# A change to a kernel

A Trainium2 kernel in raw Bass. Each change is traced through the code before it is run; then its result is given, and at the end why.

## The inputs

From the reference program:

~~~python
kernel_name = 'mk_flamingo_gated_d2_seqx_r8_ba0e2f'
~~~

The reference program's inputs, by name, type and shape:

~~~text
x: float32 [8, 56, 128]
ctx_1024: float32 [8, 1500, 128]
g_xattn: float32 [2]
g_ffn: float32 [2]
L0_ffn_w_q: float32 [128, 1024]
L0_ffn_keys: float32 [8, 32, 2, 64]
L0_ffn_w_down: float32 [8192, 128]
L0_ffn_w_up: float32 [8192, 128]
L1_xattn_Wq: float32 [128, 128]
L1_xattn_bq: float32 [128]
L1_xattn_Wk: float32 [128, 128]
L1_xattn_bk: float32 [128]
L1_xattn_Wv: float32 [128, 128]
L1_xattn_bv: float32 [128]
L1_xattn_Wo: float32 [128, 128]
L1_xattn_bo: float32 [128]
L1_ffn_W_router: float32 [128, 8]
L1_ffn_b_router: float32 [8]
L1_ffn_W1: float32 [8, 128, 512]
L1_ffn_b1: float32 [8, 512]
L1_ffn_W2: float32 [8, 512, 128]
L1_ffn_b2: float32 [8, 128]
~~~

## The kernel

This version passes the check below. Parts that the changes do not touch are left out, as marked.

~~~python
from contextlib import ExitStack
import concourse.bass as bass
from concourse import mybir
ALU = mybir.AluOpType
ACT = mybir.ActivationFunctionType
AX_X = mybir.AxisListType.X
F32 = mybir.dt.float32
BF16 = mybir.dt.bfloat16
F16 = mybir.dt.float16
I32 = mybir.dt.int32
U32 = mybir.dt.uint32
P = 128
BIG = 1.0e20
EPS = 1.0e-5
def view(ap, dims, offset=0):
    return bass.AP(tensor=ap.tensor, offset=ap.offset + offset, ap=[list(ap.ap[0])] + dims)
def build_gated_layers(nc, x_T, ctx_T, ctx_nat, g_xattn, g_ffn, weights, fold_w, w_tab, W1, W2, out):
    NB, NJ, D = out.shape
    NI = ctx_T.shape[1] // NB
    TOK = NB * NJ
    LB = P // NB
    C = 100
    NS = NI // C
    assert NS * C == NI and NS < LB and D == P
    BS = LB * (NJ + NS - 2)
    assert NI <= 2048
    STEPS = NJ + NS - 1
    PADJ = NS - 1
    JW = NJ + PADJ
    SLOT = C + 1
    OFF = float(NS * SLOT + 1)
    NEVER = 4096.0
    assert 2 * LB * SLOT - OFF <= 2048
    PIECE = 500
    NPIECE = NI // PIECE
    SPP = PIECE // C
    PAIRS = NB // 2
    UN = NPIECE * PAIRS
    J64 = P // 2
    SQ_RING, D_RING = 3, 3
    TB = 5
    NTB = STEPS // TB
    assert NTB * TB == STEPS
    KRING = 4
    STORES = 8
    VALUE_BANKS = (0, 1, 4, 5, 6, 7)
    EARLY_VALUES = 16
    DT_STEPS = PIECE // C
    NHK, NK = 8, 32
    FOLD = fold_w.shape[1] // 3 * 2
    NH = 16
    DH = D // NH
    HQ = NH * NJ
    NCH = -(-NI // P)
    VT, VTW = NH // 2, 2 * DH + 1
    VW = VT * VTW
    UNITS = NH // 2 * NPIECE
    PRODUCTS = ((0, 0), (1, 0), (2, 0), (0, 2), (0, 1), (1, 1))
    NPR = len(PRODUCTS) * 2 * DH
    KPIECE = 375
    KPB = NI // KPIECE
    NKP = NB * KPB
    KBANKS = (4, 5, 6, 7)
    KEYS_OF_CHUNK = [0, 1] + 7 * [3] + 5 * [2]
    KEY_STEPS = [range(sum(KEYS_OF_CHUNK[:k]), sum(KEYS_OF_CHUNK[:k + 1])) for k in range(NTB)]
    assert KPIECE * KPB == NI and KRING == len(KBANKS) and NKP == sum(KEYS_OF_CHUNK)
    MAXROW_AT = 10
    LEAD = 4
    DUE = [min(3 * (g + 1), 2 * (g + 1) + LEAD, (NB - 1) * UNITS) for g in range(NB * NCH)]
    assert all(DUE[b * NCH + MAXROW_AT - 1] >= (b + 1) * UNITS for b in range(NB - 1))
    NE, F = W1.shape[0], W1.shape[2]
    FC = F // P
    TT = TOK // 4
    CUT = 3 * TT
    LN_COLS = ((0, TOK),) + 3 * ((0, CUT), (CUT, TOK))
    LN_BANK = (0, 0, 7, 0, 3, 0, 3)
    PAIR_COLS = ((0, 2 * NJ), (2 * NJ, TOK))
    CODES = [(k * TB, TB) for k in range(NTB - 1)] + [(STEPS - TB, TB - 1), (STEPS - 1, 1)]
    NCODES = len(CODES)
    TILES = (range(3), range(3, 4))
    assert CUT % NJ == 0
    with ExitStack() as ctx:
        def sb(name, shape, dt=F32):
            return ctx.enter_context(nc.sbuf_tensor(name, shape, dt))
        def sem(name):
            return ctx.enter_context(nc.semaphore(name))
        banks = ctx.enter_context(nc.psum_tensor("banks", [P, 8, 512], F32))
        ps = [banks[:, i, :] for i in range(8)]
        ctxT = sb("ctxT", [P, NB * NI])
        N_DIST, N_NAT, N_JUMP, N_R = NB * BS + P, 4 * NS * D, NJ * C, (STEPS + 1) * SLOT
# ... lines 91 to 95 left out
        N_B = TB * C
        NVALS = NCH * NB * VW + 32
# ... lines 98 to 100 left out
        KQW = -(-3 * KPIECE // 2)
# ... lines 102 to 106 left out
        NW = NS * D
# ... lines 108 to 114 left out
        R = arena[:, o_R:]
        mring = work[:, 0:2 * N_B]
        dts = work[:, 2 * N_B:4 * N_B]
# ... lines 118 to 125 left out
        def later(rows, n, dt=F32):
            nonlocal taken
            words = n if dt == F32 else -(-n // 2)
            ap = work[0:rows, taken:taken + words]
            taken += words
            assert taken <= 10 * N_B + TB * SLOT
            return ap if dt == F32 else ap.bitcast(dt)
# ... lines 133 to 141 left out
        ident = sb("ident", [P, P])
        wts = sb("wts", [P, weights.shape[1]])
        at = 0
        def weight(n):
            nonlocal at
            at += n
            return wts[:, at - n:at]
# ... lines 149 to 153 left out
        key_parts = nc.dram_tensor("key_parts", (NB, 3, P, NI), BF16, kind="Internal").ap()
        G = 2 * DH
# ... lines 156 to 170 left out
        ZW = STEPS + 1
        zt = mring[:, 0:NB * ZW].rearrange("p (b j) -> p b j", b=NB)
        hit_at = mring[:, NB * ZW:NB * ZW + 2 * SLOT]
        EB = work[0:C, 6 * N_B:6 * N_B + NB * ZW // 2].bitcast(F16).rearrange("c (b j) -> c b j", b=NB)
        assert NB * ZW + 2 * SLOT <= 2 * N_B and NB * ZW <= 2 * N_B
        EDGES = NJ + 1
# ... lines 177 to 184 left out
        U = work[:, 8 * N_B:8 * N_B + NB // 2 * D].rearrange("p (t d) -> p t d", d=D)
# ... lines 186 to 202 left out
        SUM_BANK = (6, 7, 5, 4)
# ... lines 204 to 219 left out
        KPW = NH // 2 * NI // 2
        kp_words = [ctxT[:, 0:KPW], ctxT[:, KPW:2 * KPW], arena[:, o_kp:o_kp + KPW]]
        KP = [w.bitcast(BF16).rearrange("p (m i) -> p m i", m=NH // 2) for w in kp_words]
        assert o_kp + 4 * NHK * 2 * D <= o_R + N_R and KPW <= 4 * NHK * 2 * D
        QP = arena[:, o_att + 2 * HQ:o_att + 6 * HQ].bitcast(BF16).rearrange(
# ... lines 225 to 227 left out
        QS = later(P, 3 * 2 * TOK, BF16).rearrange("p (x n) -> p x n", x=3)
# ... lines 229 to 233 left out
        both = arena[:, o_att + 6 * HQ:o_att + 6 * HQ + 8 * NJ]
# ... lines 235 to 241 left out
        OAB = QS.rearrange("p x n -> p (x n)").bitcast(F32)[:, 0:2 * TOK].rearrange("p (a n) -> p a n", a=2)
# ... lines 243 to 281 left out
        s_turn = sem("distances_turned")
        s_dot = sem("dots_ready")
        s_d2 = sem("squared_distances_ready")
        s_dist = sem("distances_ready")
        s_dt = sem("distances_by_lane")
        s_dtc = sem("distances_by_lane_copied")
        s_scan = sem("column_scanned")
# ... lines 289 to 376 left out
        def piece(a, u):
            n, g = u // PAIRS, u % PAIRS
            return a.rearrange("p (b i) -> p b i", b=NB)[:, 2 * g:2 * g + 2, n * PIECE:(n + 1) * PIECE]
        def rises_of(k):
            o = N_B - C if k == NCODES - 1 else 0
            return rises[:, o:o + CODES[k][1] * C]
        def left_of(k):
            return left_last[:, :] if k == NCODES - 1 else left[k % 2][:, 0:CODES[k][1] * C]
# ... lines 385 to 392 left out
            def store_keys(n):
                sp.wait_ge(s_kx[2], n + 1)
                i = n % KPB * KPIECE
                sp.dma_start(key_parts[n // KPB, :, :, i:i + KPIECE].rearrange("x p i -> p x i"),
                             kq[n % STORES]).then_inc(s_kd[n % STORES], 16)
# ... lines 398 to 409 left out
            def load_key_parts(b):
                for c, (kx, _) in enumerate(PRODUCTS):
                    if b < 2 and c >= 2:
                        sp.wait_ge(s_kpl[b][c % 2], 16 * (c // 2))
                    sp.dma_start(KP[b % 3][c:NPR:len(PRODUCTS), :, :],
                                 key_parts[b, kx].rearrange("(m r) i -> r m i", r=2 * DH)
                                 ).then_inc(s_kpl[b % 3][c % 2], 16)
# ... lines 417 to 434 left out
        def _(pool):
            n = 0
            def done(ins):
                nonlocal n
                n += 1
                ins.then_inc(s_pool, 1)
            done(nc.gpsimd.memset(ident[:, :], 0.0))
            done(nc.gpsimd.iota(pidx[:, :], [[1, 1]], base=0, channel_multiplier=1))
            done(nc.gpsimd.memset(first[:, :], 0.0))
# ... lines 444 to 446 left out
            done(nc.gpsimd.iota(rowc2[:, :], [[2 * SLOT, NS]], base=2 - int(OFF), channel_multiplier=2,
                                allow_small_or_imprecise_dtypes=True))
            pool.wait_ge(s_pool, n)
            done(nc.gpsimd.affine_select(out=ident[:, :], in_=ident[:, :], compare_op=ALU.not_equal, fill=1.0,
                                         base=0, pattern=[[-1, P]], channel_multiplier=1))
            done(nc.gpsimd.affine_select(out=first[:, :], in_=first[:, :], compare_op=ALU.not_equal, fill=1.0,
                                         base=0, pattern=[[-LB, NB]], channel_multiplier=1))
            bv_ = blk[:, :].rearrange("p (b s) -> p b s", s=LB)
            done(nc.gpsimd.affine_select(out=bv_, in_=bv_, compare_op=ALU.is_ge, fill=0.0,
                                         base=0, pattern=[[-LB, NB], [0, LB]], channel_multiplier=1))
            pool.wait_ge(s_pool, n)
            nc.gpsimd.affine_select(out=bv_, in_=bv_, compare_op=ALU.is_ge, fill=0.0,
                                    base=LB - 1, pattern=[[LB, NB], [0, LB]], channel_multiplier=-1
                                    ).then_inc(s_const, 1)
            s_t = s_tabs
            done2 = lambda ins: ins.then_inc(s_t, 1)
            pool.wait_ge(s_lane32, 1)
            done2(nc.gpsimd.tensor_scalar(mk[:, 0:1], l32[:, :], float(DH), None, ALU.is_lt))
            done2(nc.gpsimd.tensor_scalar(mk2[:, :], l32[:, :], float(2 * DH), None, ALU.is_lt))
            pool.wait_ge(s_t, 2)
            done2(nc.gpsimd.tensor_tensor(mk[:, 1:2], mk2[:, :], mk[:, 0:1], ALU.subtract))
            done2(nc.gpsimd.tensor_scalar(mku[:, :], mk2[:, :], -1.0, 1.0, ALU.mult, ALU.add))
            pool.wait_ge(s_dt, NTB)
            for r in range(STORES):
                pool.wait_ge(s_kd[r], 16 * len(range(r, NKP, STORES)))
            vt = vals[:, 0:NCH * NB * VW].rearrange("p (c g w) -> p c g w", g=VT, w=VTW)
            nc.gpsimd.memset(vt[:, :, :, 2 * DH], 1.0).then_inc(s_vz, 1)
            nc.gpsimd.memset(vals[:, NCH * NB * VW:], 0.0).then_inc(s_vz, 1)
            nc.gpsimd.memset(vt[:, NCH - 1::NCH, 0, 0:32 - VTW], 0.0).then_inc(s_vz, 1)
            pool.wait_ge(s_hit, 1)
            nc.gpsimd.memset(U, 0.0).then_inc(s_laid, 1)
            nc.gpsimd.tensor_copy(rows16x, rowc2[:, :].unsqueeze(2).broadcast_to([C, NS, EDGES])).then_inc(s_laid, 1)
            pool.wait_ge(s_ebc, 2)
            done2(nc.gpsimd.iota(kiota, [[0, 2 * NHK], [1, NK]], base=-NK, channel_multiplier=0,
                                 allow_small_or_imprecise_dtypes=True))
            for t in range(4):
                pool.wait_ge(s_idx, t + 1)
                for h in range(NHK):
                    c = t * NHK + h
                    nc.gpsimd.indirect_dma_start(
                        out=gath[:, t, h, :], out_offset=None, in_=w_tab[:, :],
                        in_offset=bass.IndirectOffsetOnAxis(ap=idx[:, c:c + 1], axis=0)).then_inc(s_gath[t], 16)
            pool.wait_ge(s_t, 5)
            done2(nc.gpsimd.memset(QP[NPR:P, :, :, :], 0.0))
            pool.wait_ge(s_t, 6)
            done2(nc.gpsimd.memset(sel, 0.0))
            done2(nc.gpsimd.memset(identb, 0.0))
            pool.wait_ge(s_t, 8)
            selv = sel.rearrange("p (t m) -> p t m", m=32)
            done2(nc.gpsimd.affine_select(out=selv, in_=selv, compare_op=ALU.not_equal, fill=1.0, base=-2 * DH,
                                          pattern=[[-32, 4], [0, 32]], channel_multiplier=1))
            done2(nc.gpsimd.affine_select(out=identb, in_=identb, compare_op=ALU.not_equal, fill=1.0, base=0,
                                          pattern=[[-1, P]], channel_multiplier=1))
            pool.wait_ge(s_t, 10)
            pool.wait_ge(s_ex, NB // 2)
            nc.gpsimd.memset(ctxT[NPR:P, 0:2 * KPW], 1.0 + 0x3F80 / 2.0 ** 23).then_inc(s_one, 1)
            pool.wait_ge(s_otok, 4)
            pool.wait_ge(s_one, 1)
            nc.gpsimd.memset(kp_words[2][NPR:P, :], 1.0 + 0x3F80 / 2.0 ** 23).then_inc(s_one, 1)
            pool.wait_ge(s_one, 2)
            nc.gpsimd.iota(eiota[:, :, :], [[0, 4], [1, NE]], base=-NE, channel_multiplier=0,
                           allow_small_or_imprecise_dtypes=True).then_inc(s_et, 1)
            nc.gpsimd.memset(sele, 0.0).then_inc(s_et, 1)
            for part in range(3):
                pool.wait_ge(s_et, 2 + part)
                nc.gpsimd.affine_select(out=sele, in_=sele, compare_op=ALU.not_equal, fill=1.0, base=-part * NE,
                                        pattern=[[-1, NE], [0, P]], channel_multiplier=1).then_inc(s_et, 1)
            pool.wait_ge(s_t, 10)
            steps = 0
            def step(ins):
                nonlocal steps
                steps += 1
                ins.then_inc(s_nst, 1)
                pool.wait_ge(s_nst, steps)
            half = lambda i: nd[:, i, :]
            for b in range(NB - 1):
                pool.wait_ge(s_dnc, b + 1)
                step(nc.gpsimd.tensor_tensor(
                    masked[:, :].rearrange("p (x m q) -> p x m q", m=2, q=NJ),
# ... lines 526 to 530 left out
                nc.gpsimd.tensor_tensor(half(1), half(1), mku[:, 0:1].broadcast_to([P, 2 * NJ]), ALU.add
                                        ).then_inc(s_ndm, 1)
                pool.wait_ge(s_rcp, b + 1)
                step(nc.gpsimd.tensor_tensor(half(0), half(0), half(1), ALU.mult))
                nc.gpsimd.tensor_tensor(OAB[:, :, b * NJ:(b + 1) * NJ], half(0).rearrange("p (a q) -> p a q", a=2),
# ... lines 536 to 538 left out
        def _(act):
# ... lines 540 to 543 left out
            def squares(u):
                act.wait_ge(s_ctx[u], 16)
                if u >= SQ_RING:
                    act.wait_ge(s_dot, u - SQ_RING + 1)
                nc.scalar.activation(sqT[:, u % SQ_RING, :, :], piece(ctxT, u), ACT.Square).then_inc(s_sq, 1)
            def dist_of(u):
                n, g = u // PAIRS, u % PAIRS
                act.wait_ge(s_turn, u + 1)
                nc.scalar.activation(view(dist[:, :], [[JW, SPP], [BS, 2], [1, NJ]], 2 * g * BS + n * SPP * JW + PADJ),
                                     view(ps[2 + 4 * (u % 2)][0:C, :], [[P, SPP], [J64, 2], [1, NJ]]), ACT.Sqrt
                                     ).then_inc(s_dist, 1)
            squares(0)
            act.wait_ge(s_mw, 1)
            for i, (lo, hi) in enumerate(PAIR_COLS):
                act.wait_ge(s_var, i + 1)
                nc.scalar.activation(rstd[:, lo:hi], ps[i][:, lo:hi], ACT.Sqrt, bias=epsc[:, 0:1]).then_inc(s_std, 1)
            squares(1)
            squares(2)
            def lane_distances(q):
                act.wait_ge(s_dt, q + 1)
                if q >= 2:
                    act.wait_ge(s_scan, DT_STEPS * (q - 1))
                nc.scalar.activation(dts[:, (q % 2) * PIECE:(q % 2 + 1) * PIECE], ps[q % 2][:, 0:PIECE],
                                     ACT.Copy).then_inc(s_dtc, 1)
            def key_step(n):
                if n < NKP:
                    act.wait_ge(s_kp, n + 1)
                    if n >= STORES:
                        act.wait_ge(s_kd[n % STORES], 16 * (n // STORES))
                    nc.scalar.activation(kq[n % STORES][:, 0, :], ps[KBANKS[n % KRING]][:, 0:KPIECE], ACT.Identity,
                                         bias=cols[:, 1:2]).then_inc(s_kx[0], 1)
                for x in (1, 2):
                    m = n - x
                    if 0 <= m < NKP:
                        act.wait_ge(s_kr[x - 1], m + 1)
                        nc.scalar.activation(kq[m % STORES][:, x, :], ps[KBANKS[m % KRING]][:, 0:KPIECE], ACT.Identity,
                                             bias=cols[:, 1:2]).then_inc(s_kx[x], 1)
            def rise_signs(k):
                act.wait_ge(s_rise, k + 1)
                if k >= 1:
                    act.wait_ge(s_nv, min(k, NTB - 1))
                nc.scalar.activation(rises_of(k), rise[k % 2][:, 0:CODES[k][1] * C], ACT.Sign).then_inc(s_sgn, 1)
            for u in range(UN):
                if u % PAIRS == 1 and u > 1:
                    lane_distances(u // PAIRS - 1)
                dist_of(u)
                if u + SQ_RING < UN:
                    squares(u + SQ_RING)
            lane_distances(2)
            rise_signs(0)
            act.wait_ge(s_w, 16)
            key_step(0)
            lane_distances(3)
            for k in range(2, NTB):
                for i in KEY_STEPS[k]:
                    key_step(i)
                    if i == KEY_STEPS[k][0]:
                        rise_signs(k - 1)
                if k + 2 < NTB:
                    lane_distances(k + 2)
            rise_signs(NTB - 1)
            rise_signs(NTB)
            for n in range(NKP, NKP + 2):
                key_step(n)
# ... lines 608 to 611 left out
            for n in range(NCH // 4 * NB):
                b, i = n // (NCH // 4), n % (NCH // 4)
                act.wait_ge(s_vp, n + 1)
                tail = NI - (NCH - 1) * P if i == NCH // 4 - 1 else P
                for r, c0, c1 in ((P, 0, 4),) if tail == P else ((P, 0, 3), (tail, 3, 4)):
                    dst = vals[0:r, (b * NCH + 4 * i + c0) * VW:(b * NCH + 4 * i + c1) * VW].rearrange(
                        "p (c g w) -> p c g w", g=VT, w=VTW)
# ... lines 619 to 623 left out
            def path_sums(g):
                act.wait_ge(s_ex, g + 1)
                for par in range(2):
                    nc.scalar.activation(U[64 * par:64 * par + NJ, g, :], ps[SUM_BANK[g]][64 * par:64 * par + NJ, 0:D],
                                         ACT.Copy).then_inc(s_u, 1)
            for step in range(2):
                act.wait_ge(s_fold, step + 1)
                nc.scalar.activation(fold[:, :], ps[3], ACT.Copy).then_inc(s_fold_sb, 1)
            for g in range(NB // 2):
                path_sums(g)
            def deviation(k):
                lo, hi = LN_COLS[k]
                act.wait_ge(s_var, k)
                nc.scalar.activation(rstd[:, lo:hi], ps[LN_BANK[k]][:, lo:hi], ACT.Sqrt, bias=epsc[:, 0:1]
                                     ).then_inc(s_std, 1)
            for part, tiles in enumerate(TILES):
                act.wait_ge(s_xnk, part + 1)
                t0, t1 = tiles[0], tiles[-1] + 1
                nc.scalar.activation(x_tok[:, t0:t1, :], ps[4 + part][0:TT, t0 * D:t1 * D].rearrange(
                    "p (t d) -> p t d", d=D), ACT.Copy).then_inc(s_xnc, 1)
            act.wait_ge(s_sq2, 1)
            nc.scalar.activation(ssq[:, :], ssq[:, :], ACT.Sqrt, bias=epsc[0:TT, 0:1], scale=1.0 / D
                                 ).then_inc(s_dtok, 1)
            def gelu(t):
                if t == 0:
                    act.wait_ge(s_rtok, 1)
                act.wait_ge(s_hcol, t + 1)
                nc.scalar.activation(hcol[:, t, :], hcol[:, t, :], ACT.Gelu, scale=rtok[:, t:t + 1]
                                     ).then_inc(s_gelu, 1)
# ... lines 653 to 656 left out
            def maxima_rows(b):
                act.wait_ge(s_nmt, b + 1)
                nc.scalar.activation(QP[NPR:NPR + 3, :, b, :], maxrows[b % 2], ACT.Copy).then_inc(s_nmc, 1)
            def head_sums(b):
                act.wait_ge(s_pv, NCH * (b + 1))
                if b >= 1:
                    act.wait_ge(s_ob, b)
                nc.scalar.activation(Osb.rearrange("p a m q -> p (a m q)"), ps[6 + b % 2][:, 0:4 * NJ], ACT.Copy
                                     ).then_inc(s_oc, 1)
            def denominators(b):
                act.wait_ge(s_den, b + 1)
                nc.scalar.activation(both[:, 4 * NJ:8 * NJ], ps[6 + b % 2][:, 256:256 + 4 * NJ], ACT.Copy
                                     ).then_inc(s_dnc, 1)
            def query_rows(half, m, bank):
                act.wait_ge(s_ql, half * NH // 2 + m + 1)
                nc.scalar.activation(QP[0:NPR, m, half * NB // 2:(half + 1) * NB // 2, :],
                                     ps[bank][0:NPR, 0:TOK].rearrange("p (b n) -> p b n", n=2 * NJ), ACT.Copy
                                     ).then_inc(s_qpa, 1)
# ... lines 675 to 701 left out
            def hidden(i):
                act.wait_ge(s_h, i + 1)
                if i >= 4:
                    act.wait_ge(s_yu, i - 3)
                nc.scalar.activation(hT[:, i % 4, :], ps[5 + i % 2][:, 0:TOK], ACT.Relu, bias=b1s[:, i:i + 1]
                                     ).then_inc(s_hc, 1)
# ... lines 708 to 713 left out
            act.wait_ge(s_wtT, 1)
            nc.scalar.activation(wT, ps[2].bitcast(BF16)[0:3 * NE, 0:TOK], ACT.Copy).then_inc(s_wtc, 1)
            for e in range(NE):
                if e + 1 < NE:
                    hidden(FC * (e + 1))
                act.wait_ge(s_wb, e + 1)
                if e >= 2:
                    act.wait_ge(s_yc, e - 1)
                nc.scalar.activation(wBs[:, e % 2, :], ps[3 + e % 2][:, 0:TOK], ACT.Copy).then_inc(s_wbc, 1)
                if e + 1 < NE:
                    for i in range(1, FC):
# ... lines 725 to 729 left out
        def _(ve):
            n = 0
            def link(ins):
                nonlocal n
                n += 1
                ins.then_inc(s_dve, 1)
                ve.wait_ge(s_dve, n)
# ... lines 737 to 766 left out
            def centre(k):
                lo, hi = LN_COLS[k]
                ve.wait_ge(s_mean, k)
                link(nc.vector.tensor_tensor(xc[:, lo:hi], xT[:, lo:hi], ps[LN_BANK[k]][:, lo:hi], ALU.subtract))
                nc.vector.tensor_tensor(xsq[:, lo:hi], xc[:, lo:hi], xc[:, lo:hi], ALU.mult).then_inc(s_cen, 1)
            def scale(k):
                lo, hi = LN_COLS[k]
                ve.wait_ge(s_std, k)
                link(nc.vector.reciprocal(rstd[:, lo:hi], rstd[:, lo:hi]))
                nc.vector.tensor_tensor(xnT[:, lo:hi], xc[:, lo:hi], rstd[:, lo:hi], ALU.mult).then_inc(s_xn, 1)
# ... lines 777 to 796 left out
            ve.wait_ge(s_bb, 1)
            nc.vector.tensor_copy(bbc[:, :], ps[7][:, 0:PAIRS]).then_inc(s_bbe, 1)
            ve.wait_ge(s_bbe, 1)
            def d2_of(u):
                ve.wait_ge(s_dot, u + 1)
                if u >= D_RING:
                    ve.wait_ge(s_turn, u - D_RING + 1)
                g = u % PAIRS
                nc.vector.tensor_scalar(sd[:, u % D_RING, :], ps[4 + u % 2][:, 0:PIECE], bbc[:, g:g + 1], 0.0,
                                        ALU.add, ALU.max).then_inc(s_d2, 1)
# ... lines 807 to 809 left out
                def add_alignment(part):
                    t0, t1 = TILES[part][0], TILES[part][-1] + 1
                    ve.wait_ge(s_uT, part + 1)
                    x4 = xT[:, :].rearrange("p (t a j) -> p t a j", a=2, j=NJ)[:, t0:t1, :, :]
                    nc.vector.scalar_tensor_tensor(
                        out=x4, in0=ps[(3, 6)[part]][:, :].rearrange("p (t a j) -> p t a j", a=2, j=64)[
                            :, t0:t1, :, 0:NJ], scalar=gt[:, 0:1], in1=x4, op0=ALU.mult, op1=ALU.add
                        ).then_inc(s_xr, 1)
                    ve.wait_ge(s_xr, part + 1)
# ... lines 819 to 859 left out
                def down(t):
                    ve.wait_ge(s_gath[t], 16 * NHK)
                    link(nc.vector.tensor_tensor(pr, gath[:, t, :, 0:D], x_tok[:, t, :].unsqueeze(1).broadcast_to(
                        [TT, NHK, D]), ALU.mult))
                    nc.vector.tensor_reduce(hcol[:, t, :], pr, AX_X, ALU.add).then_inc(s_hcol, 1)
                    ve.wait_ge(s_hcol, t + 1)
                def up(t):
                    ve.wait_ge(s_gelu, t + 1)
                    link(nc.vector.tensor_tensor(hcol[:, t, :], hcol[:, t, :], score[:, t, :], ALU.mult))
                    link(nc.vector.tensor_tensor(pr, gath[:, t, :, D:], hcol[:, t, :].unsqueeze(2).broadcast_to(
                        [TT, NHK, D]), ALU.mult))
                    nc.vector.tensor_reduce(x_tok[:, t, :], view(prod[0:TT, :], [[1, D], [D, NHK]]), AX_X, ALU.add
                                            ).then_inc(s_otok, 1)
                    ve.wait_ge(s_otok, t + 1)
                def add_memory(part):
                    lo, hi = LN_COLS[3 + part]
                    ve.wait_ge(s_oT, part + 1)
                    nc.vector.scalar_tensor_tensor(out=xT[:, lo:hi], in0=ps[(1, 6)[part]][:, lo:hi], scalar=gt[:, 2:3],
                                                   in1=xT[:, lo:hi], op0=ALU.mult, op1=ALU.add).then_inc(s_xr, 1)
                    ve.wait_ge(s_xr, 3 + part)
# ... lines 880 to 909 left out
                def reduce_scores(b, u):
                    k = b * UNITS + u
                    ve.wait_ge(s_s1, k + 1)
                    nc.vector.tensor_reduce(mx3[:, b % 2, u // NPIECE, u % NPIECE:u % NPIECE + 1],
                                            ps[k % 2][0:2 * NJ, 0:PIECE], AX_X, ALU.max
                                            ).then_inc(s_mx, 1)
                def reduce_pair(m):
                    ve.wait_ge(s_s1, NPIECE * (m + 1))
                    b0 = NPIECE * (m % 2)
                    nc.vector.tensor_reduce(mx3[:, 0, m, :], banks[0:2 * NJ, b0:b0 + NPIECE, 0:PIECE], AX_X,
                                            ALU.max).then_inc(s_mx, NPIECE)
# ... lines 921 to 937 left out
                def invert(b):
                    ve.wait_ge(s_ndm, b + 1)
                    nc.vector.reciprocal(nd[:, 1, :], nd[:, 1, :]).then_inc(s_rcp, 1)
# ... lines 941 to 962 left out
                def chained(ins):
                    nonlocal n
                    n += 1
                    ins.then_inc(s_dve, 1)
# ... lines 967 to 980 left out
                def add_attention(part):
                    lo, hi = LN_COLS[5 + part]
                    ve.wait_ge(s_wo, part + 1)
                    link(nc.vector.tensor_scalar(xc[:, lo:hi], ps[1][:, lo:hi], cols[:, 2:3], None, ALU.add))
                    nc.vector.scalar_tensor_tensor(out=xT[:, lo:hi], in0=xc[:, lo:hi], scalar=gt[:, 1:2],
                                                   in1=xT[:, lo:hi], op0=ALU.mult, op1=ALU.add).then_inc(s_xr, 1)
                    ve.wait_ge(s_xr, 5 + part)
# ... lines 988 to 999 left out
            def expert_layer():
# ... lines 1001 to 1030 left out
                for e in range(NE):
                    ve.wait_ge(s_yu, FC * (e + 1))
                    ve.wait_ge(s_wbc, e + 1)
                    dst = xsq if e == 0 else xc
                    ins = nc.vector.scalar_tensor_tensor(
                        out=dst[:, :], in0=ps[7 if e % 2 else 0][:, 0:TOK], scalar=b2s[:, e:e + 1],
                        in1=wBs[:, e % 2, :], op0=ALU.add, op1=ALU.mult)
                    ins.then_inc(s_yc, 1)
# ... lines 1039 to 1043 left out
            shift = [LB - 1] + list(range(LB - 1)) + [2 * LB - 1] + list(range(LB, 2 * LB - 1))
            three = lambda a: a.rearrange("p (t c) -> p t c", c=C)
            def jump_inputs(k):
                t, n = CODES[k]
                nc.vector.tensor_tensor(three(left_of(k)), R_slot(t, n, 1, C), R_slot(t, n, 0, C), ALU.is_lt)
                nc.vector.tensor_tensor(three(rise[k % 2][:, 0:n * C]), R_slot(t + 1, n, 0, C),
                                        three(mring[:, t % (2 * TB) * C:(t % (2 * TB) + n) * C]), ALU.subtract
                                        ).then_inc(s_rise, 1)
            def rows_not_left(k):
                n = CODES[k][1]
                ve.wait_ge(s_sgn, k + 1)
                nc.vector.tensor_tensor(never[k % 2][:, 0:n * C], rises_of(k), left_of(k), ALU.is_lt
                                        ).then_inc(s_nv, 1)
            def jump_targets(k):
                t, n = CODES[k]
                ve.wait_ge(s_code, k + 1)
                nc.vector.tensor_tensor_scan(where[:, t * SLOT:(t + n) * SLOT], gate[:, 0:n * SLOT],
                                             ps[3 - k % 2][:, 0:n * SLOT], 0.0, ALU.add, ALU.max).then_inc(s_carry, 1)
            D2_AT = {1: (6,), 3: (7,), 5: (8, 9), 7: (10,), 8: (11,)}
            for t in range(STEPS):
                for u in D2_AT.get(t, ()):
                    d2_of(u)
                m = mring[:, (t % (2 * TB)) * C:(t % (2 * TB) + 1) * C]
                if t >= 1:
                    ve.wait_ge(s_scan, t)
                nc.vector.tensor_tensor(m, R_slot(t, 1, 1, C), R_slot(t, 1, 0, C), ALU.min)
                link(nc.vector.stream_shuffle(R_slot(t + 1, 1, 0, 1), R_slot(t, 1, C, 1), shift))
                if t % DT_STEPS == 0:
                    ve.wait_ge(s_dtc, t // DT_STEPS + 1)
                d = dts[:, (t % (2 * DT_STEPS)) * C:(t % (2 * DT_STEPS) + 1) * C]
                nc.vector.tensor_tensor_scan(view(R, [[1, C]], (t + 1) * SLOT + 1), m, d,
                                             R[:, (t + 1) * SLOT:(t + 1) * SLOT + 1], ALU.min, ALU.add
                                             ).then_inc(s_scan, 1)
                if t % TB == 0 and t >= 2 * TB:
                    rows_not_left(t // TB - 2)
                if t % TB == 1 and t >= TB:
                    jump_inputs(t // TB - 1)
                if t == STEPS - 2:
                    rows_not_left(NTB - 2)
                    ve.wait_ge(s_scan, t + 1)
                    ve.wait_ge(s_code, NTB - 2)
                    jump_inputs(NTB - 1)
                if t % TB == 4 and t >= 2 * TB:
                    jump_targets(t // TB - 2)
            ve.wait_ge(s_scan, STEPS)
            rows_not_left(NTB - 1)
            jump_inputs(NTB)
            jump_targets(NTB - 2)
            rows_not_left(NTB)
            jump_targets(NTB - 1)
            jump_targets(NTB)
            nc.vector.tensor_scalar(zt[:, :, 0:1], first[:, :].unsqueeze(2), -OFF, None, ALU.mult)
            ve.wait_ge(s_carry, NCODES)
            for t in range(STEPS - 1, 0, -1):
                if t < STEPS - 1:
                    ve.wait_ge(s_hop, STEPS - 1 - t)
                e = e_last[:, 0:1] if t == STEPS - 1 else ps[2][:, t:t + 1]
                nc.vector.scalar_tensor_tensor(
                    out=hit_at.rearrange("p (c k) -> p c k", k=2),
# ... lines 1103 to 1111 left out
            def edges_less_rows(g):
                ve.wait_ge(s_ebc, g // 2 + 1)
                nc.vector.tensor_tensor(
                    above[g % 2][:, :, 0:EDGES * NS].rearrange("c b (s x) -> c b s x", s=NS),
                    bass.AP(tensor=EB.tensor, offset=EB.offset + 2 * g * ZW,
                            ap=[EB.ap[0], [ZW, 2], [1, NS], [1, EDGES]]),
                    rows16x.unsqueeze(1).broadcast_to([C, 2, NS, EDGES]), ALU.subtract
                    ).then_inc(s_above, 1)
            def edges_not_above(g):
                ve.wait_ge(s_above, g + 1)
                if g:
                    ve.wait_ge(s_pm, 2 * g)
                nc.vector.tensor_scalar(begun, above[g % 2][:, :, 0:EDGES * NS], 0.0, None, ALU.is_le
                                        ).then_inc(s_begun, 1)
            def path_masks(g):
                ve.wait_ge(s_begun, g + 1)
                if g >= 2:
                    ve.wait_ge(s_ex, g - 1)
                for par in range(2):
                    nc.vector.scalar_tensor_tensor(
                        out=Pm[:, g % 2, :, par * NJ:(par + 1) * NJ],
                        in0=above[g % 2][:, par, 0:EDGES * NS].rearrange("c (s x) -> c s x", s=NS)[:, :, 1:EDGES],
                        scalar=0.0, in1=begun[:, par, :].rearrange("c (s x) -> c s x", s=NS)[:, :, 0:NJ],
                        op0=ALU.is_ge, op1=ALU.mult
                        ).then_inc(s_pm, 1)
# ... lines 1137 to 1153 left out
        def _(pe):
            def mean_of(k):
                lo, hi = LN_COLS[k]
                nc.tensor.matmul(ps[LN_BANK[k]][:, lo:hi], meanw[:, :], xT[:, lo:hi], start=True, stop=True
                                 ).then_inc(s_mean, 1)
            def variance_of(k):
                lo, hi = LN_COLS[k]
                pe.wait_ge(s_cen, k + 1)
                nc.tensor.matmul(ps[LN_BANK[k]][:, lo:hi], meanw[:, :], xsq[:, lo:hi], start=True, stop=True
                                 ).then_inc(s_var, 1)
            def dots(u):
                n, g = u // PAIRS, u % PAIRS
                pe.wait_ge(s_ctx[u], 16)
                if u < 2:
                    pe.wait_ge(s_xm, u + 1)
                else:
                    pe.wait_ge(s_d2, u - 1)
                for h in range(2):
                    nc.tensor.matmul(ps[4 + u % 2][h * J64:(h + 1) * J64, 0:PIECE], xm2[:, 2 * g + h, :],
                                     piece(ctxT, u)[:, h, :], start=True, stop=False, skip_group_check=True)
                pe.wait_ge(s_sq, u + 1)
                for h in range(2):
                    last = nc.tensor.matmul(ps[4 + u % 2][h * J64:(h + 1) * J64, 0:PIECE], ones[:, 0:J64],
                                            sqT[:, u % SQ_RING, h, :], start=False, stop=True,
                                            skip_group_check=True)
                last.then_inc(s_dot, 1)
            def turn(u):
                pe.wait_ge(s_d2, u + 1)
                if u >= 2:
                    pe.wait_ge(s_dist, u - 1)
                for s in range(SPP):
                    last = nc.tensor.transpose(view(ps[2 + 4 * (u % 2)][0:C, :], [[1, P]], s * P),
                                               sd[:, u % D_RING, s * C:(s + 1) * C], ident[:, :])
                last.then_inc(s_turn, 1)
            def keep_busy(bank, n, cols=TB * C):
                for _ in range(n):
                    nc.tensor.matmul(bank[:, 0:cols], one16[:, :], steps16[:, 0:cols], start=True, stop=True,
                                     skip_group_check=True)
            pe.wait_ge(s_mw, 1)
            pe.wait_ge(s_x, 16)
            for i, (lo, hi) in enumerate(PAIR_COLS):
                nc.tensor.matmul(ps[i][:, lo:hi], meanw[:, :], xT[:, lo:hi], start=True, stop=True).then_inc(s_mean, 1)
            for i, (lo, hi) in enumerate(PAIR_COLS):
                pe.wait_ge(s_cen, i + 1)
                nc.tensor.matmul(ps[i][:, lo:hi], meanw[:, :], xsq[:, lo:hi], start=True, stop=True).then_inc(s_var, 1)
            dots(0)
            pe.wait_ge(s_cen, 3)
            for g in range(PAIRS):
                last = nc.tensor.matmul(ps[7][:, g:g + 1], xn2[:, 2 * g:2 * g + 2, :].rearrange("p b j -> p (b j)"),
                                        ones[:, 0:1], start=True, stop=True)
            last.then_inc(s_bb, 1)
            pe.wait_ge(s_pool, 9)
            pe.wait_ge(s_const, 3)
            def lane_columns(q):
                if q >= 2:
                    pe.wait_ge(s_dtc, q - 1)
                for i in range(DT_STEPS):
                    t = q * DT_STEPS + i
                    src = view(dist[:, :], [[JW - 1, P]], t + PADJ)
                    last = nc.tensor.transpose(ps[q % 2][:, i * C:(i + 1) * C], src, ident[0:C, 0:C])
                last.then_inc(s_dt, 1)
            def keys_of(n):
                if n >= KRING:
                    pe.wait_ge(s_kx[2], n - KRING + 1)
                nc.tensor.matmul(ps[KBANKS[n % KRING]][:, 0:KPIECE], Wk_sb[:, :],
                                 ctxT[:, n * KPIECE:(n + 1) * KPIECE], start=True, stop=False,
                                 skip_group_check=True).then_inc(s_kp, 1)
            def take_off(n, x):
                pe.wait_ge(s_kx[x], n + 1)
                nc.tensor.matmul(ps[KBANKS[n % KRING]][:, 0:KPIECE], minusb[:, :], kq[n % STORES][:, x, :],
                                 start=False, stop=(x == 1), skip_group_check=True).then_inc(s_kr[x], 1)
            def key_step(n):
                if n + 1 < NKP:
                    keys_of(n + 1)
                if n < NKP:
                    take_off(n, 0)
                if n >= 1:
                    take_off(n - 1, 1)
            def jump_codes(k):
                pe.wait_ge(s_nv, k + 1)
                if k >= 2:
                    pe.wait_ge(s_carry, k - 1)
                bank, n = ps[3 - k % 2], CODES[k][1]
                inner = view(bank, [[SLOT, n], [1, C]], 1)
                nc.tensor.matmul(bank[:, 0:n * SLOT], one16[:, :], steps16[:, 0:n * SLOT], start=True, stop=False,
                                 skip_group_check=True)
                nc.tensor.matmul(inner, one16[:, :], left_of(k), start=False, stop=False,
                                 skip_group_check=True)
                nc.tensor.matmul(inner, never16[:, :], never[k % 2][:, 0:n * C], start=False, stop=True,
                                 skip_group_check=True).then_inc(s_code, 1)
            def value(i):
                n, k = i // 4, i % 4
                b, c = i // NCH, i % NCH
                if k == 0 and n >= 6:
                    pe.wait_ge(s_vc, n - 5)
                rows = min(P, NI - c * P)
                last = nc.tensor.matmul(ps[VALUE_BANKS[n % 6]][0:rows, k * D:(k + 1) * D],
                                        ctxT[:, b * NI + c * P:b * NI + c * P + rows], Wv_sb, start=True, stop=True)
                if k == 3:
                    last.then_inc(s_vp, 1)
            for u in range(1, UN):
                dots(u)
                turn(u - 1)
                if u % PAIRS == 1 and u > 1:
                    pe.wait_ge(s_dist, u - 1)
                    lane_columns(u // PAIRS - 1)
            turn(UN - 1)
            pe.wait_ge(s_w, 16)
            pe.wait_ge(s_blk, 1)
            pe.wait_ge(s_dist, UN)
            lane_columns(2)
            keys_of(0)
            key_step(0)
            lane_columns(3)
            for k in range(2, NTB):
                for i in KEY_STEPS[k]:
                    key_step(i)
                    if i == KEY_STEPS[k][0]:
                        jump_codes(k - 2)
                if k + 2 < NTB:
                    lane_columns(k + 2)
                if k >= NTB - 2:
                    pe.wait_ge(s_dtc, k + 1)
                    for i in range(4 * (k + 2 - NTB), 4 * (k + 3 - NTB)):
                        value(i)
            jump_codes(NTB - 2)
            pe.wait_ge(s_kx[2], NKP - 3)
            for i in range(8, 12):
                value(i)
            jump_codes(NTB - 1)
            pe.wait_ge(s_kx[2], NKP - 2)
            for i in range(12, 14):
                value(i)
            jump_codes(NTB)
            key_step(NKP)
            for i in range(14, EARLY_VALUES):
# ... lines 1290 to 1336 left out
            def sums_transposed(part):
                pe.wait_ge(s_u, 2 * (TILES[part][-1] + 1))
                for t in TILES[part]:
                    last = nc.tensor.transpose(ps[(3, 6)[part]][:, t * P:(t + 1) * P], U[:, t, :], ident[:, :])
                last.then_inc(s_uT, 1)
            def similarities(t):
                nc.tensor.matmul(ps[t][0:TT, :], xT[:, t * TT:(t + 1) * TT], fold[:, :],
                                 start=True, stop=True).then_inc(s_sim, 1)
            def tokens(part):
                for t in TILES[part]:
                    last = nc.tensor.matmul(ps[4 + part][0:TT, t * D:(t + 1) * D], xT[:, t * TT:(t + 1) * TT],
                                            cmat[:, :], start=True, stop=True)
                last.then_inc(s_xnk, 1)
# ... lines 1350 to 1367 left out
            for part, tiles in enumerate(TILES):
# ... lines 1369 to 1380 left out
                nc.tensor.matmul(ps[2][:, lo:hi], Wq_sb, xc[:, lo:hi], start=True, stop=True).then_inc(s_q, 1)
            def query_rows(half, m, bank):
                n0 = half * TOK
                for x in range(3):
                    last = nc.tensor.matmul(ps[bank][0:NPR, 0:TOK], picks[:, m, x, :], QS[:, x, n0:n0 + TOK],
                                            start=(x == 0), stop=(x == 2))
                last.then_inc(s_ql, 1)
# ... lines 1388 to 1396 left out
            def project_output(part):
                lo, hi = LN_COLS[5 + part]
                pe.wait_ge(s_ob, hi // NJ)
                for half in range(2):
                    last = nc.tensor.matmul(ps[1][:, lo:hi], WoAB[:, half, :], OAB[:, half, lo:hi],
                                            start=(half == 0), stop=(half == 1))
                last.then_inc(s_wo, 1)
# ... lines 1404 to 1417 left out
            def maxima_to_rows(b):
                pe.wait_ge(s_np, b + 1)
                if b >= 2:
                    pe.wait_ge(s_ob, b - 1)
                for pair in range(NH // 2):
                    last = nc.tensor.transpose(maxrows[b % 2][:, pair, :], npart[:, pair, :],
                                               identb[0:2 * NJ, 0:2 * NJ])
                last.then_inc(s_nmt, 1)
# ... lines 1426 to 1506 left out
            def hidden(i):
                e, c = i // FC, i % FC
                if i >= 2:
                    pe.wait_ge(s_hc, i - 1)
                nc.tensor.matmul(ps[5 + i % 2][:, 0:TOK], W1s[:, e, c * P:(c + 1) * P], xnT[:, :],
                                 start=True, stop=True).then_inc(s_h, 1)
            def output(i):
                e, c = i // FC, i % FC
                pe.wait_ge(s_hc, i + 1)
                if c == 0 and e >= 2:
                    pe.wait_ge(s_yc, e - 1)
                nc.tensor.matmul(ps[7 if e % 2 else 0][:, 0:TOK], W2s[:, i, :], hT[:, i % 4, :],
                                     start=(c == 0), stop=(c == FC - 1)).then_inc(s_yu, 1)
# ... lines 1520 to 1546 left out
_INS = ["x_T", "ctx_T", "ctx_nat", "g_xattn", "g_ffn", "weights", "fold_w", "w_tab", "L1_ffn_W1", "L1_ffn_W2"]
def laid_weights(inputs, np):
    v = lambda name: np.asarray(inputs["L1_" + name], np.float32)
    WoAB, bvAB = np.zeros((P, 2, P), np.float32), np.zeros((P, 2), np.float32)
    Wo, bv = v("xattn_Wo").reshape(2, 4, 16, P), v("xattn_bv").reshape(2, 4, 16)
    for half in range(2):
        for q in range(4):
            WoAB[32 * q:32 * q + 16, half], bvAB[32 * q:32 * q + 16, half] = Wo[half, q], bv[half, q]
    NE = v("ffn_b2").shape[0]
    return np.concatenate([
        v("xattn_Wk"), np.stack([v("xattn_bq"), v("xattn_bk"), v("xattn_bo")], axis=1), v("xattn_Wq"), v("xattn_Wv"),
        WoAB.reshape(P, -1), bvAB, v("ffn_W_router"), v("ffn_b1").reshape(NE, -1, P).transpose(2, 0, 1).reshape(P, -1),
        v("ffn_b2").T, np.tile(v("ffn_b_router"), (P, 1))], axis=1)
def laid_fold(inputs, np):
    keys = np.asarray(inputs["L0_ffn_keys"], np.float32)
    kt = np.zeros((2, 64, 2, 4, 2, 32), np.float32)
    for a in range(2):
        kt[a, :, :, :, a, :] = keys.reshape(4, 2, 32, 2, 64)[:, a].transpose(3, 2, 0, 1)
    wq = np.asarray(inputs["L0_ffn_w_q"]).reshape(P, -1, P).transpose(2, 1, 0)
    return np.concatenate([wq.reshape(P, -1), kt.reshape(P, -1)], axis=1)
def kernel(**inputs):
# ... lines 1568 to 1580 left out
    for name in _INS:
        a = np.ascontiguousarray(laid[name])
        arrays[f"in_{name}"] = a
        args.append(nc.dram_tensor(f"in_{name}", a.shape, mybir.dt.from_np(a.dtype), kind="ExternalInput").ap())
    shape = np.asarray(inputs["x"]).shape
    args.append(nc.dram_tensor("out_x", shape, mybir.dt.float32, kind="ExternalOutput").ap())
# ... lines 1587 to 1590 left out
~~~

## The check

Each version is built for the chip and then run in the instruction-level simulator with its race detector on. The run must end, and the outputs must be finite and agree with the reference within bounds. A version can fail by a data race, a semaphore race, a deadlock, NaN or inf, wrong values, a read of memory that it has not written, or a refusal by the build. The simulator fills memory that was never written with NaN and refuses most reads of bytes that still belong to an earlier tile.

## Change 1, to the kernel above

~~~diff
--- before.py
+++ after.py
@@ -61,6 +61,8 @@
     KPB = NI // KPIECE
     NKP = NB * KPB
     KBANKS = (4, 5, 6, 7)
+    SPLIT = 3
+    lanes_done = lambda q: q + min(q, SPLIT)
     KEYS_OF_CHUNK = [0, 1] + 7 * [3] + 5 * [2]
     KEY_STEPS = [range(sum(KEYS_OF_CHUNK[:k]), sum(KEYS_OF_CHUNK[:k + 1])) for k in range(NTB)]
     assert KPIECE * KPB == NI and KRING == len(KBANKS) and NKP == sum(KEYS_OF_CHUNK)
@@ -466,7 +468,7 @@
             pool.wait_ge(s_t, 2)
             done2(nc.gpsimd.tensor_tensor(mk[:, 1:2], mk2[:, :], mk[:, 0:1], ALU.subtract))
             done2(nc.gpsimd.tensor_scalar(mku[:, :], mk2[:, :], -1.0, 1.0, ALU.mult, ALU.add))
-            pool.wait_ge(s_dt, NTB)
+            pool.wait_ge(s_dt, lanes_done(NTB))
             for r in range(STORES):
                 pool.wait_ge(s_kd[r], 16 * len(range(r, NKP, STORES)))
             vt = vals[:, 0:NCH * NB * VW].rearrange("p (c g w) -> p c g w", g=VT, w=VTW)
@@ -560,11 +562,14 @@
             squares(1)
             squares(2)
             def lane_distances(q):
-                act.wait_ge(s_dt, q + 1)
-                if q >= 2:
-                    act.wait_ge(s_scan, DT_STEPS * (q - 1))
-                nc.scalar.activation(dts[:, (q % 2) * PIECE:(q % 2 + 1) * PIECE], ps[q % 2][:, 0:PIECE],
-                                     ACT.Copy).then_inc(s_dtc, 1)
+                parts = ((0, C), (C, PIECE)) if q < SPLIT else ((0, PIECE),)
+                for i, (lo, hi) in enumerate(parts):
+                    act.wait_ge(s_dt, lanes_done(q) + 1 + i)
+                    if q >= 2 and i == 0:
+                        act.wait_ge(s_scan, DT_STEPS * (q - 1))
+                    src = ps[1 - q % 2] if q < SPLIT and i == 0 else ps[q % 2]
+                    nc.scalar.activation(dts[:, (q % 2) * PIECE + lo:(q % 2) * PIECE + hi], src[:, lo:hi],
+                                         ACT.Copy).then_inc(s_dtc, 1)
             def key_step(n):
                 if n < NKP:
                     act.wait_ge(s_kp, n + 1)
@@ -584,7 +589,7 @@
                     act.wait_ge(s_nv, min(k, NTB - 1))
                 nc.scalar.activation(rises_of(k), rise[k % 2][:, 0:CODES[k][1] * C], ACT.Sign).then_inc(s_sgn, 1)
             for u in range(UN):
-                if u % PAIRS == 1 and u > 1:
+                if u % PAIRS == 0 and u > 1:
                     lane_distances(u // PAIRS - 1)
                 dist_of(u)
                 if u + SQ_RING < UN:
@@ -1059,7 +1064,7 @@
                 ve.wait_ge(s_code, k + 1)
                 nc.vector.tensor_tensor_scan(where[:, t * SLOT:(t + n) * SLOT], gate[:, 0:n * SLOT],
                                              ps[3 - k % 2][:, 0:n * SLOT], 0.0, ALU.add, ALU.max).then_inc(s_carry, 1)
-            D2_AT = {1: (6,), 3: (7,), 5: (8, 9), 7: (10,), 8: (11,)}
+            D2_AT = {1: (6,), 3: (7,), 5: (8,), 6: (9,), 7: (10,), 9: (11,)}
             for t in range(STEPS):
                 for u in D2_AT.get(t, ()):
                     d2_of(u)
@@ -1069,7 +1074,9 @@
                 nc.vector.tensor_tensor(m, R_slot(t, 1, 1, C), R_slot(t, 1, 0, C), ALU.min)
                 link(nc.vector.stream_shuffle(R_slot(t + 1, 1, 0, 1), R_slot(t, 1, C, 1), shift))
                 if t % DT_STEPS == 0:
-                    ve.wait_ge(s_dtc, t // DT_STEPS + 1)
+                    ve.wait_ge(s_dtc, lanes_done(t // DT_STEPS) + 1)
+                if t % DT_STEPS == 1 and t < SPLIT * DT_STEPS:
+                    ve.wait_ge(s_dtc, lanes_done(t // DT_STEPS + 1))
                 d = dts[:, (t % (2 * DT_STEPS)) * C:(t % (2 * DT_STEPS) + 1) * C]
                 nc.vector.tensor_tensor_scan(view(R, [[1, C]], (t + 1) * SLOT + 1), m, d,
                                              R[:, (t + 1) * SLOT:(t + 1) * SLOT + 1], ALU.min, ALU.add
@@ -1161,7 +1168,7 @@
                 pe.wait_ge(s_cen, k + 1)
                 nc.tensor.matmul(ps[LN_BANK[k]][:, lo:hi], meanw[:, :], xsq[:, lo:hi], start=True, stop=True
                                  ).then_inc(s_var, 1)
-            def dots(u):
+            def dots(u, between=lambda: None):
                 n, g = u // PAIRS, u % PAIRS
                 pe.wait_ge(s_ctx[u], 16)
                 if u < 2:
@@ -1171,6 +1178,7 @@
                 for h in range(2):
                     nc.tensor.matmul(ps[4 + u % 2][h * J64:(h + 1) * J64, 0:PIECE], xm2[:, 2 * g + h, :],
                                      piece(ctxT, u)[:, h, :], start=True, stop=False, skip_group_check=True)
+                between()
                 pe.wait_ge(s_sq, u + 1)
                 for h in range(2):
                     last = nc.tensor.matmul(ps[4 + u % 2][h * J64:(h + 1) * J64, 0:PIECE], ones[:, 0:J64],
@@ -1206,11 +1214,16 @@
             pe.wait_ge(s_const, 3)
             def lane_columns(q):
                 if q >= 2:
-                    pe.wait_ge(s_dtc, q - 1)
+                    pe.wait_ge(s_dtc, lanes_done(q - 1) + (q == SPLIT))
+                if 1 <= q < SPLIT:
+                    pe.wait_ge(s_dtc, lanes_done(q))
                 for i in range(DT_STEPS):
                     t = q * DT_STEPS + i
                     src = view(dist[:, :], [[JW - 1, P]], t + PADJ)
-                    last = nc.tensor.transpose(ps[q % 2][:, i * C:(i + 1) * C], src, ident[0:C, 0:C])
+                    bank = ps[1 - q % 2] if q < SPLIT and i == 0 else ps[q % 2]
+                    last = nc.tensor.transpose(bank[:, i * C:(i + 1) * C], src, ident[0:C, 0:C])
+                    if i == 0 and q < SPLIT:
+                        last.then_inc(s_dt, 1)
                 last.then_inc(s_dt, 1)
             def keys_of(n):
                 if n >= KRING:
@@ -1251,12 +1264,15 @@
                                         ctxT[:, b * NI + c * P:b * NI + c * P + rows], Wv_sb, start=True, stop=True)
                 if k == 3:
                     last.then_inc(s_vp, 1)
+            def lanes_of_piece(n):
+                pe.wait_ge(s_dist, PAIRS * (n + 1))
+                lane_columns(n)
             for u in range(1, UN):
-                dots(u)
+                if u % PAIRS == 1 and u > 1:
+                    dots(u, lambda: lanes_of_piece(u // PAIRS - 1))
+                else:
+                    dots(u)
                 turn(u - 1)
-                if u % PAIRS == 1 and u > 1:
-                    pe.wait_ge(s_dist, u - 1)
-                    lane_columns(u // PAIRS - 1)
             turn(UN - 1)
             pe.wait_ge(s_w, 16)
             pe.wait_ge(s_blk, 1)
@@ -1273,7 +1289,7 @@
                 if k + 2 < NTB:
                     lane_columns(k + 2)
                 if k >= NTB - 2:
-                    pe.wait_ge(s_dtc, k + 1)
+                    pe.wait_ge(s_dtc, lanes_done(k + 1))
                     for i in range(4 * (k + 2 - NTB), 4 * (k + 3 - NTB)):
                         value(i)
             jump_codes(NTB - 2)
~~~

### Trace

1. Hunks in order.
- Constants: `SPLIT = 3` and `lanes_done(q) = q + min(q, 3)`.
- Pool: the `s_dt` wait becomes `lanes_done(NTB)`.
- ACT `lane_distances`: two parts for q<3, columns 0:100 and 100:500, with part 0 read from the other of ps[0]/ps[1]. Touches dts, `s_dt`, `s_dtc`, `s_scan`.
- ACT unit loop: the call moves from `u % PAIRS == 1` to `== 0`.
- DVE: `D2_AT` moves unit 9 from t=5 to t=6 and unit 11 from t=8 to t=9.
- DVE: `s_dtc` waits are renumbered, with one added at `t % 5 == 1`.
- PE `dots`: gains a `between` hook amid the accumulation in ps[4]/ps[5].
- PE `lane_columns`: new waits, banks and an extra increment.
- PE loop: lane columns move inside dots(5) and dots(9), before turn(4) and turn(8).
- PE values: the wait becomes `lanes_done(k + 1)`.

2. Sizes. `KEYS_OF_CHUNK` has 14 entries summing to 32, so NTB=14 and STEPS=70. A self-consistent set is NB=8, NI=1500, KPB=4, NPIECE=3, PAIRS=4, UN=12, NS=15, NJ=56, JW=70. `lanes_done` gives 0, 2, 4, 6, 7, 8 for q=0 to 5, then 16 at 13 and 17 at 14.

3. Do the `s_dt` counts match? PE increments after i=0 and after i=4 when q<3, otherwise once. The sums after q=0, 1, 2, 3 are 2, 4, 6, 7. ACT waits are 1,2; 3,4; 5,6; 7. The last lane, q=13, gives 17, which is what Pool waits for. `s_dtc` has the same series, since ACT increments once per part. Only PE raises one and only ACT the other in the printed code, so no intermediate value is ambiguous.

4. Do banks and columns agree between writer and reader?
- q=0: part 0 ps[1][0:100], rest ps[0][100:500].
- q=1: part 0 ps[0][0:100], rest ps[1][100:500].
- q=2: part 0 ps[1][0:100], rest ps[0][100:500].
- q=3: ps[1][0:500].

ACT's `src` uses the same expression. While ACT copies part 0, PE writes the other bank, so that overlap has no collision in the Trainium skill's "PSUM bank collisions" sense.

5. Can PE return to a bank that ACT still reads?
- q=1 waits `s_dtc` 2: both copies of q=0 are finished.
- q=2 waits 2 and then 4: q=1 is finished.
- q=3 waits `lanes_done(2) + 1` = 5: q=2's part 0 has left ps[1]. Its part 1 may still be read, but that is ps[0], and q=3 writes only ps[1].
- q=4 waits 6 before writing ps[0], where q=2's part 1 was.
- q=5 waits 7, the copy of q=3 out of ps[1]; q=13 waits 15, the copy of q=11.

The bank question closes for every trip.

6. q=0 now also writes ps[1]. Who used it before? The normalization mean and variance, last read by ACT's Sqrt of `PAIR_COLS[1]`. `pe.wait_ge(s_dist, PAIRS * (n + 1))` waits for dist_of(3), a later ACT instruction on a strict FIFO queue. DVE's mean read is ordered by `s_cen`. The printed PE stream has no other tenant before that point.

7. Does the hook damage the sum in ps[5]? dots(5) starts both 64-partition halves, the transposes write ps[0] and ps[1], then the squares accumulate into ps[5]. Clearing of has_written bits is per bank and quadrant according to the Trainium skill's PSUM page, so the bits of ps[5] stay set. The lambda is called at once, so `u` is still 5 or 9.

8. Deadlock around unit 5. dots(5) needs `s_d2` 4. Its hook needs `s_dist` 4, hence turn(3), already issued. ACT has run dist_of(3) and squares(6) before blocking in lane_distances(0) at u=4. `s_sq` 6 comes from squares(5), issued at ACT u=2, so dots(5) ends. ACT gets `s_dt` 1 and 2, then dist_of(4) needs turn(4), which needs only `s_d2` 5 and `s_dist` 3. Units 0 to 5 of d2_of must precede the scan loop; that loop's lines are left out, but `D2_AT` starts at 6 as before.

9. Units 6 to 9.
- t=1: d2_of(6) needs dots(6), which needs `s_d2` 5 and squares(6) from ACT u=3.
- t=3: d2_of(7) needs squares(7), behind dist_of(4), and turn(4) supplies that.
- t=5: d2_of(8) needs dots(8) and squares(8). Then the scan needs `s_dtc` 3, so dots(9) must reach its hook. That takes turn(7) with `s_d2` 8, met at t=3, and `s_dist` 8, met by dist_of(7).
- dots(9) itself waits `s_d2` 8, not 9, so no cycle forms with t=5.
- t=6: d2_of(9) needs `s_sq` 10, from squares(9) at ACT u=6, before lane_distances(1).

10. Units 10 and 11.
- t=7: dots(10) follows turn(8), whose `s_d2` 9 was met at t=5; squares(10) is at ACT u=7.
- t=9: dots(11) follows turn(9), with `s_d2` 10 from t=6. squares(11) follows lane_distances(1) and dist_of(8), whose turn(8) is issued.
- t=10: the scan needs `s_dtc` 5. turn(11) has `s_d2` 12 from t=9; ACT needs `s_scan` 5, already passed. No cycle.

After that, rise_signs(0) needs jump_inputs(0), run at t=6. lane_distances(3) needs `s_scan` 10, past t=9, and `s_dt` 7 from PE, which needs only `s_dtc` 5.

11. Does each scan read distances already copied? t=0 waits 1 and t=1 waits 2; t=5 waits 3 and t=6 waits 4; t=10 waits 5 and t=11 waits 6; t=15 waits 7; t=65 waits 17. Trips between them ride on these values. Could ACT overwrite a live half? q=2 waits `s_scan` 5 in part 0, and part 1 follows on the same queue; q=3 waits 10. Closed.

12. Are the dist values present? Lane s at step t reads 69s+t+14, strip s with j=t-s. q=0 needs strips 0 to 4, piece 0, complete at `s_dist` 4. Later strips give only pads: s=5, t=4 is 363, below the first written 364. q=1 needs strips up to 9, complete at 8. ACT now holds dist_of(4) and dist_of(8) until the lane transposes finish, which is stricter than before.

13. keys_of(0) in ps[4] follows turn(10), which waited for d2_of(10); ps[5] follows turn(11). The first values use ps[0] after `s_dtc` 16, lane 12 copied. Values 4 to 7 use ps[1] after 17, lane 13. Operands stay legal: TensorE writes PSUM, and ACT reads PSUM and writes SBUF. Left-out lines might hold other `s_dt` or `s_dtc` waits; nothing printed shows one.

14. No fault follows from the printed lines. The riskiest new access is q=3 rewriting ps[1] after q=2's part 0, closed by `lanes_done(q - 1) + (q == SPLIT)` = 5. The tightest wait chain, t=5 against dots(9), is closed by dots(9) needing only `s_d2` 8. The forecast is that the version passes.

Verdict before the run: it passes the check (chance of passing: 88 in 100).

### Result

The version passed the check. It also gave the right result on a Trainium2 chip.

## Why change 1 passed

A near version failed with a data race:

~~~text
PsumBankConflict: PSUM bank conflict (core 0): Activation READ(banks) and the earlier PE WRITE(banks) both use PSUM bank 3, partitions 0-31, and nothing orders them: the earlier instruction is PE instruction #62 and engine Activation is only synchronized with PE instructions through #51.
Prior Instruction I-3061 :  PE Matmult out=[dt.float32@banks_set+1536:[[4096, 100], [1, 128]]] in=[dt.float32@ident_set:[[128, 128], [1, 128]], dt.float32@arena_set+20540:[[29411, 128], [1, 100]]] start_tensor_calc=True stop_tensor_calc=True is_transpose=True tile_size=(128, 128) tile_position=(0, 0)  update:S[distances_turned]++1
[cut]
~~~

From that version to this one:

~~~diff
--- before.py
+++ after.py
@@ -568,5 +568,5 @@
                     if q >= 2 and i == 0:
                         act.wait_ge(s_scan, DT_STEPS * (q - 1))
-                    src = ps[3] if q < SPLIT and i == 0 else ps[q % 2]
+                    src = ps[1 - q % 2] if q < SPLIT and i == 0 else ps[q % 2]
                     nc.scalar.activation(dts[:, (q % 2) * PIECE + lo:(q % 2) * PIECE + hi], src[:, lo:hi],
                                          ACT.Copy).then_inc(s_dtc, 1)
@@ -1215,11 +1215,11 @@
             def lane_columns(q):
                 if q >= 2:
-                    pe.wait_ge(s_dtc, lanes_done(q - 1))
+                    pe.wait_ge(s_dtc, lanes_done(q - 1) + (q == SPLIT))
                 if 1 <= q < SPLIT:
-                    pe.wait_ge(s_dtc, lanes_done(q - 1) + 1)
+                    pe.wait_ge(s_dtc, lanes_done(q))
                 for i in range(DT_STEPS):
                     t = q * DT_STEPS + i
                     src = view(dist[:, :], [[JW - 1, P]], t + PADJ)
-                    bank = ps[3] if q < SPLIT and i == 0 else ps[q % 2]
+                    bank = ps[1 - q % 2] if q < SPLIT and i == 0 else ps[q % 2]
                     last = nc.tensor.transpose(bank[:, i * C:(i + 1) * C], src, ident[0:C, 0:C])
                     if i == 0 and q < SPLIT:
~~~

It most easily breaks where part 0 of an early lane gets a second PSUM bank. `turn(u)` makes `SPP` = 5 transposes of 128 columns from `ps[2 + 4 * (u % 2)]`. That is 640 columns, so the fifth lands in bank 3 for even u and bank 7 for odd u.

The near version put part 0 in `ps[3]`. The message's write starts at 1536 = 3*512 and increments `distances_turned`. Counting printed PE instructions from 1, #51 is the first lane transpose inside dots(5) and #62 is the fifth transpose of turn(4). Part 0 of ACT's `lane_distances(0)` waits only for that first transpose, and turn(4) waits only for `s_d2` 5 and `s_dist` 3, so nothing orders its write with ACT's read. The message prints no operand for the read, but its bound of #51 fits only q=0, part 0 among the printed ACT reads of bank 3: `dist_of(2)` waits for turn(2), which is earlier, and `dist_of(4)` waits for #62 itself.

This version uses `ps[1 - q % 2]`, bank 1 or 0, which `turn` never reaches. The reuse this creates is closed by `pe.wait_ge(s_dtc, lanes_done(q))` for q=1, 2 and by `+ (q == SPLIT)`, value 5, for q=3.

The deciding rule, no unordered access by two engines to one bank and quadrant, comes from the message and from the Trainium skill's PSUM page. The 640-column spill comes from the code.

The trace in hindsight. The forecast was right. Steps 4 to 6 decided it: banks 0 and 1, their reuse waits, and no other tenant in the printed PE stream. The five-transpose spill of `turn` into banks 3 and 7 was never computed.

Step 10 is false in "from PE, which needs only `s_dtc` 5": `key_step(0)` comes before `lane_columns(3)`, and its `take_off(0, 0)` also waits for `s_kx[0]` 1. ACT supplies that before `lane_distances(3)`.

Step 14 is false in "dots(9) needing only `s_d2` 8": its hook also needs `s_dist` 8 and its end `s_sq` 10, as step 9 says.

Steps 8 and 13 leaned on left-out lines for d2_of(0) to d2_of(5) and other waits; the pass settles these for the simulator's check.

To carry over. When a change moves data to another PSUM bank, compute the full column extent of each existing write through a flat view: five 128-column transposes starting at one bank occupy the next bank too. Then check the waits on both sides of each reuse.
